# A change to a kernel

A Trainium2 kernel in Tile for eight cores. Each change is traced through the code before it is run; then its result is given, and at the end why.

## The inputs

From the reference program:

~~~python
kernel_name = 'mk_xattn_seq_d1_seqx_r4_2f29ba'
~~~

The reference program's inputs, by name, type and shape, before any split over the cores:

~~~text
x: bfloat16 [8, 256, 512]
ctx_2048: bfloat16 [8, 256, 512]
L0_xattn_ln1_w: bfloat16 [512]
L0_xattn_ln1_b: bfloat16 [512]
L0_xattn_ln2_w: bfloat16 [512]
L0_xattn_ln2_b: bfloat16 [512]
L0_xattn_maa_x: bfloat16 [512]
L0_xattn_maa_w1: bfloat16 [512, 160]
L0_xattn_maa_w2: bfloat16 [5, 32, 512]
L0_xattn_maa_stack: bfloat16 [5, 512]
L0_xattn_time_decay: bfloat16 [512]
L0_xattn_decay_w1: bfloat16 [512, 64]
L0_xattn_decay_w2: bfloat16 [64, 512]
L0_xattn_faaaa: bfloat16 [32, 16]
L0_xattn_Wr: bfloat16 [512, 512]
L0_xattn_Wk: bfloat16 [512, 512]
L0_xattn_Wv: bfloat16 [512, 512]
L0_xattn_Wg: bfloat16 [512, 512]
L0_xattn_Wo: bfloat16 [512, 512]
L0_xattn_gn_w: bfloat16 [512]
L0_xattn_gn_b: bfloat16 [512]
L0_xattn_ffn_maa_k: bfloat16 [512]
L0_xattn_ffn_maa_r: bfloat16 [512]
L0_xattn_ffn_Wk: bfloat16 [512, 512]
L0_xattn_ffn_Wr: bfloat16 [512, 512]
L0_xattn_ffn_Wv: bfloat16 [512, 512]
~~~

## The kernel

This version passes the check below.

~~~python
import concourse.bass as bass
from concourse import mybir
from concourse.libnrt import CoreAddress, get_dma_mask_from_physical, logical_to_physical_core_id
ACT = mybir.ActivationFunctionType
ALU = mybir.AluOpType
ET = mybir.EngineType
BF = mybir.dt.bfloat16
F32 = mybir.dt.float32
PRE = "L0_xattn_"
EPS = 1e-5
NWARM = 10
NWARM2 = 6
def input_shard_spec():
    return {
        "x": (("core_a", "core_b", "hbm"), None, None),
        "ctx_2048": (("core_a", "core_b", "hbm"), None, None),
    }
def kernel(tc, ins, outs):
    nc = tc.nc
    g = {k[len(PRE):]: v for k, v in ins.items() if k.startswith(PRE)}
    x_d, ctx_d, out = ins["x"], ins["ctx_2048"], outs[0]
    V, S, G, T, Y = nc.vector, nc.scalar, nc.gpsimd, nc.tensor, nc.sync
    with (
        tc.sbuf_pool(name="sb", bufs=1) as sb,
        tc.psum_pool(name="pa", bufs=3) as pa,
        tc.psum_pool(name="pt", bufs=2) as pt,
    ):
        def tile(shape, dt, name, **kw):
            return sb.tile(shape, dt, name=name, **kw)
        def big(name):
            return pa.tile([128, 1024], F32, name=name, tag="A")
        def bank(name, shape=(128, 512), dt=F32):
            return pt.tile(list(shape), dt, name=name, tag="T")
        fl = lambda t: t[:].rearrange("p h j t -> p (h j t)")
        q128 = lambda ap: ap.rearrange("(a p) -> a p", p=128)
        def hj(name, dt=BF):
            return tile([128, 2, 4, 128], dt, name)
        def jh(ap):
            return ap.rearrange("p (j h t) -> p h j t", j=4, h=2)
        with tc.manual_schedule(engines={ET.PE, ET.Activation, ET.DVE, ET.Pool, ET.SP}):
            eps = tile([128, 1], F32, "eps")
            dum = tile([128, 1], F32, "dum")
            V.memset(eps[:], EPS)
            S.activation(dum[:], eps[:], ACT.Abs_reciprocal_sqrt)
            x_sb = tile([128, 2, 512], BF, "x_sb")
            xv = x_d[0].rearrange("(h p) e -> p h e", h=2)
            rows1 = tile([20, 128], BF, "rows1")
            rows2 = tile([28, 128], BF, "rows2")
            for h in range(2):
                Y.dma_start(out=x_sb[:, h, :], in_=xv[:, h, :])
            Y.dma_start(out=rows1[0:4, :], in_=q128(g["ln1_w"][:]))
            Y.dma_start(out=rows1[4:8, :], in_=q128(g["ln1_b"][:]))
            Y.dma_start(out=rows1[8:16, :], in_=ctx_d[0, 0:2, :].rearrange("r (a p) -> (r a) p", p=128))
            Y.dma_start(out=rows1[16:20, :], in_=q128(g["maa_x"][:]))
            w1 = tile([128, 4, 160], BF, "w1")
            Y.dma_start(out=w1[:], in_=g["maa_w1"][:, :].rearrange("(a p) f -> p a f", p=128))
            wvn = tile([128, 4, 512], BF, "wvn")
            Y.dma_start(out=wvn[:], in_=g["Wv"][:, :].rearrange("(a p) f -> p a f", p=128))
            m2a = tile([128, 512], BF, "m2a")
            m2b = tile([32, 512], BF, "m2b")
            msta = tile([128, 512], BF, "msta")
            mstb = tile([1, 512], BF, "mstb")
            dw1 = tile([128, 4, 64], BF, "dw1")
            dw2 = tile([65, 512], BF, "dw2")
            Y.dma_start(out=m2a[:], in_=g["maa_w2"][0:4].rearrange("i k e -> (i k) e"))
            Y.dma_start(out=msta[0:128:32, :], in_=g["maa_stack"][0:4, :])
            Y.dma_start(out=dw1[:], in_=g["decay_w1"][:, :].rearrange("(a p) f -> p a f", p=128))
            Y.dma_start(out=dw2[0:64, :], in_=g["decay_w2"][:, :])
            Y.dma_start(out=dw2[64:65, :], in_=g["time_decay"][:].unsqueeze(0))
            WT = {}
            def load_t(n):
                WT[n] = tile([128, 4, 512], BF, "wt_" + n)
                Y.dma_start_transpose(out=WT[n][:], in_=g[n][:, :])
            load_t("Wk")
            load_t("Wr")
            s0 = tile([128, 4, 16], BF, "s0")
            Y.dma_start(out=m2b[:], in_=g["maa_w2"][4])
            Y.dma_start(out=mstb[:], in_=g["maa_stack"][4:5, :])
            Y.dma_start(out=s0[:], in_=ctx_d[0, 2:18, :].flatten().rearrange("(j p d) -> p j d", j=4, p=128))
            load_t("Wg")
            for n, nm in enumerate(["faaaa", "gn_w", "gn_b", "ln2_w", "ln2_b", "ffn_maa_k", "ffn_maa_r"]):
                src = g[nm][:, :].rearrange("(a h) k -> a (h k)", a=4) if nm == "faaaa" else q128(g[nm][:])
                Y.dma_start(out=rows2[4 * n:4 * n + 4, :], in_=src)
            load_t("Wo")
            load_t("ffn_Wk")
            load_t("ffn_Wr")
            load_t("ffn_Wv")
            ident = tile([128, 128], BF, "ident")
            b1 = tile([128, 128], BF, "b1")
            ones = tile([128, 512], BF, "ones")
            V.memset(ones[:], 1.0)
            G.memset(ident[:], 0.0)
            G.affine_select(out=ident[:], in_=ident[:], compare_op=ALU.not_equal, fill=1.0, base=0,
                            pattern=[[-1, 128]], channel_multiplier=1)
            def hot(ap, n):
                for _ in range(n):
                    T.matmul(ap, lhsT=ones[:, 0:128], rhs=ones[:], start=True, stop=True, skip_group_check=True)
            def warm(n, w=512):
                wu = bank("wu")
                for _ in range(n):
                    T.matmul(wu[:, 0:w], lhsT=ones[:, 0:128], rhs=ones[:, 0:w], start=True, stop=True, skip_group_check=True)
            warm(NWARM)
            G.memset(b1[:], 1.0)
            bv = b1[:].rearrange("p (h d) -> p h d", d=16)
            G.affine_select(out=bv, in_=bv, compare_op=ALU.is_ge, fill=0.0, base=0,
                            pattern=[[-16, 8], [0, 16]], channel_multiplier=1)
            G.affine_select(out=bv, in_=bv, compare_op=ALU.is_ge, fill=0.0, base=15,
                            pattern=[[16, 8], [0, 16]], channel_multiplier=-1)
            b16 = tile([128, 128], BF, "b16")
            V.tensor_scalar(b16[:], b1[:], 1.0 / 16, None, ALU.mult)
            cmat = tile([128, 128], BF, "cmat")
            V.tensor_tensor(cmat[:], ident[:], b16[:], ALU.subtract)
            m4 = tile([128, 4], F32, "m4")
            lm_ = tile([128, 1], F32, "lm_")
            m8 = tile([128, 8], F32, "m8")
            V.reduce_sum(m8[:], ident[:].rearrange("p (i c) -> p c i", c=8), axis=mybir.AxisListType.X)
            V.reduce_sum(lm_[:], ident[:, 0:64], axis=mybir.AxisListType.X)
            V.reduce_sum(m4[:], b1[:, 0:128:16].rearrange("p (a v) -> p v a", v=4), axis=mybir.AxisListType.X)
            drep = tile([128, 4, 16, 16], F32, "drep")
            kbe = tile([128, 2, 512], BF, "kbe")
            kbo = tile([128, 2, 512], BF, "kbo")
            dh = tile([65, 256], BF, "dh")
            G.memset(drep[:, :, :, 0:1], 0.0)
            G.memset(kbe[:], 0.0)
            G.memset(kbo[:], 0.0)
            G.memset(dh[64:65, :], 1.0)
            cols1 = tile([128, 20], F32, "cols1")
            ln1w, ln1b, st0, st1 = (lambda j: cols1[:, j:j + 1]), (lambda j: cols1[:, 4 + j:5 + j]), cols1[:, 8:12], cols1[:, 12:16]
            mxc = lambda j: cols1[:, 16 + j:17 + j]
            st_1 = tile([128, 2, 6], F32, "st_1")
            mv_1 = tile([128, 2, 2], F32, "mv_1")
            sd_1 = tile([128, 2], F32, "sd_1")
            z1 = tile([128, 2, 512], BF, "z1")
            lnt = [bank("lnt%d" % i_, (128, 2, 2, 128), BF) for i_ in range(2)]
            def norm_a(src, st, mv, sd, h):
                V.bn_stats(st[:, h, :], src[:, h, :])
                V.bn_aggr(mv[:, h, :], st[:, h, :])
                S.activation(sd[:, h:h + 1], mv[:, h, 1:2], ACT.Abs_reciprocal_sqrt, bias=eps[:, 0:1])
            def norm_b(src, mv, sd, z, h):
                V.tensor_scalar(z[:, h, :], src[:, h, :], mv[:, h, 0:1], sd[:, h:h + 1], ALU.subtract, ALU.mult)
            norm_a(x_sb, st_1, mv_1, sd_1, 0)
            norm_a(x_sb, st_1, mv_1, sd_1, 1)
            tp = big("tp1")
            for h in range(2):
                norm_b(x_sb, mv_1, sd_1, z1, h)
                for j in range(4):
                    T.transpose(lnt[j // 2][:, j % 2, h, :], z1[:, h, 128 * j:128 * j + 128], ident[:])
                if h == 0:
                    T.matmul(tp[:, 0:20], lhsT=rows1[:], rhs=ident[0:20, 0:20], start=True, stop=True)
            V.tensor_copy(cols1[:], tp[:, 0:20])
            S.activation(dum[:], sd_1[:, 1:2], ACT.Tanh)
            ext1 = tile([128, 4, 2, 136], BF, "ext1")
            V.tensor_copy(ext1[:, :, 0, 0:1], st1.unsqueeze(2))
            w1s = tile([128, 4, 160], BF, "w1s")
            for j in (0, 2, 1, 3):
                dst = ext1[:, j, :, 8:136].rearrange("p h (i c) -> p h c i", c=8)
                src = lnt[j // 2][:, j % 2, :, :].rearrange("p h (c i) -> p h c i", c=8)
                if j < 2:
                    V.tensor_scalar(dst, src, ln1w(j), ln1b(j), ALU.mult, ALU.add)
                else:
                    S.activation(dst, src, ACT.Identity, bias=ln1b(j), scale=ln1w(j))
            for j in range(4):
                S.activation(w1s[:, j, :], w1[:, j, :], ACT.Copy, scale=mxc(j))
            V.tensor_copy(ext1[:, :, 0, 1:8], ext1[:, :, 0, 128:135])
            V.tensor_copy(ext1[:, :, 1, 0:1], ext1[:, :, 0, 135:136])
            V.tensor_copy(ext1[:, :, 1, 1:8], ext1[:, :, 1, 128:135])
            xn = ext1[:, :, :, 8:136]
            sx = tile([128, 4, 2, 128], BF, "sx")
            V.tensor_tensor(sx[:], ext1[:, :, :, 0:128], xn, ALU.subtract)
            wvc = tile([128, 4, 512], BF, "wvc")
            for hf in range(2):
                ps = big("wvc%d" % hf)
                for e2 in range(2):
                    e = 2 * hf + e2
                    for a in range(4):
                        T.matmul(ps[:, 512 * e2 + 128 * a:512 * e2 + 128 * a + 128], lhsT=wvn[:, a, 128 * e:128 * e + 128], rhs=cmat[:], start=True, stop=True)
                S.activation(wvc[:, 2 * hf:2 * hf + 2, :], ps[:].rearrange("p (a f) -> p a f", a=2), ACT.Copy)
            xnn = tile([128, 4, 257], BF, "xnn")
            sxn = tile([128, 4, 256], BF, "sxn")
            G.tensor_copy(xnn[:, :, 0:1], st1.unsqueeze(2))
            for h in range(2):
                G.tensor_copy(xnn[:, :, 1 + 128 * h:129 + 128 * h].rearrange("p j (c i) -> p j i c", c=8), xn[:, :, h, :].rearrange("p j (i c) -> p j i c", c=8))
            G.tensor_tensor(sxn[:], xnn[:, :, 0:256], xnn[:, :, 1:257], ALU.subtract)
            warm(NWARM2)
            pxx = bank("pxx")
            pxr = lambda m, mm: pxx[0:mm, 256 * m:256 * m + 256].rearrange("p (h t) -> p h t", h=2)
            mmr = ((0, 128), (128, 32))
            for m, (c0, mm) in enumerate(mmr):
                for j in range(4):
                    T.matmul(pxr(m, mm), lhsT=w1[:, j, c0:c0 + mm], rhs=xn[:, j], start=(m == 0 and j == 0), stop=False, skip_group_check=True)
            for m, (c0, mm) in enumerate(mmr):
                for j in range(4):
                    T.matmul(pxr(m, mm), lhsT=w1s[:, j, c0:c0 + mm], rhs=sx[:, j], start=False, stop=(j == 3), skip_group_check=True)
            xxa = tile([128, 256], BF, "xxa")
            xxb = tile([32, 256], BF, "xxb")
            S.activation(xxa[:], pxx[:, 0:256], ACT.Tanh)
            def lora(specs):
                pss = [big("lora" + nm) for _, nm in specs]
                for j in range(4):
                    for k_ in range(2):
                        for (i, nm), ps in zip(specs, pss):
                            lo = 32 * i if i < 4 else 0
                            mw, mt, xx = (m2a, msta, xxa) if i < 4 else (m2b, mstb, xxb)
                            o = ps[:, 256 * j:256 * j + 256]
                            if k_ == 0:
                                T.matmul(o, lhsT=mt[lo:lo + 1, 128 * j:128 * j + 128], rhs=ones[lo:lo + 1, 0:256], start=True, stop=False, tile_position=(lo, 0))
                            else:
                                T.matmul(o, lhsT=mw[lo:lo + 32, 128 * j:128 * j + 128], rhs=xx[lo:lo + 32, :], start=False, stop=True, tile_position=(lo, 0))
                return pss
            def mix(ps, nm):
                lm = tile([128, 4, 2, 128], BF, "lm" + nm)
                V.tensor_tensor(lm[:].rearrange("p j h t -> p (j h t)"), ps[:], sx[:].rearrange("p j h t -> p (j h t)"), ALU.mult)
                return lm
            def proj(ps, src, w, part, js=range(4)):
                for j in js:
                    for e in range(4):
                        T.matmul(ps[:, 256 * j:256 * j + 256], lhsT=w[:, e, 128 * j:128 * j + 128], rhs=src(e),
                                 start=((part == 0 and j % 2 == 0 and e == 0) or (part == 2 and e == 0)), stop=(part >= 1 and e == 3), skip_group_check=True)
            ex = lambda e: xn[:, e]
            of_ = lambda t: (lambda e: t[:, e, :, :])
            lw, lk = lora([(1, "w"), (0, "k")])
            pd = bank("pd", (64, 256))
            for e in range(4):
                T.matmul(pd[:], lhsT=dw1[:, e, :], rhs=xn[:, e], start=(e == 0), stop=False)
            pk = big("pk")
            proj(pk, ex, WT["Wk"], 0, (0, 1))
            S.activation(xxb[:].rearrange("p (h c i) -> p h i c", h=2, c=8), pxx[0:32, 256:512].rearrange("p (h i c) -> p h i c", h=2, c=8), ACT.Tanh)
            lmw = mix(lw, "w")
            lmk = mix(lk, "k")
            for e in range(4):
                T.matmul(pd[:], lhsT=dw1[:, e, :], rhs=lmw[:, e, :, :], start=False, stop=(e == 3))
            S.activation(dh[0:64, :], pd[:], ACT.Tanh)
            (lr_,) = lora([(3, "r")])
            pw = big("pww")
            for j in range(4):
                T.matmul(pw[:, 256 * j:256 * j + 256], lhsT=dw2[:, 128 * j:128 * j + 128], rhs=dh[:], start=True, stop=True)
            proj(pk, ex, WT["Wk"], 0, (2, 3))
            lmr = mix(lr_, "r")
            proj(pk, of_(lmk), WT["Wk"], 1)
            V.tensor_tensor(lmr[:], lmr[:], xn, ALU.add)
            e1 = hj("e1", F32)
            kt, wt = hj("kt"), hj("wt")
            S.activation(e1[:], jh(pw[:]), ACT.Exp)
            S.activation(kt[:], jh(pk[:]), ACT.Copy)
            (lv_,) = lora([(2, "v")])
            S.activation(fl(wt), fl(e1), ACT.Exp, scale=-1.0)
            pr_ps = big("pr")
            proj(pr_ps, of_(lmr), WT["Wr"], 2)
            ts = tile([128, 960], F32, "ts")
            wl = tile([128, 896], BF, "wl")
            src, off, n = fl(e1), 0, 512
            for _ in range(4):
                pv = src.rearrange("p (m s c) -> p m s c", s=2, c=8)
                dst = ts[:, off:off + n]
                V.tensor_tensor(dst.rearrange("p (m c) -> p m c", c=8), pv[:, :, 0, :], pv[:, :, 1, :], ALU.add)
                src, off, n = dst, off + n, n // 2
            S.activation(wl[:], ts[:, 0:896], ACT.Exp, scale=-1.0)
            lmv = mix(lv_, "v")
            V.tensor_tensor(lmv[:], lmv[:], xn, ALU.add)
            w2, w4, w8 = wl[:, 0:512], wl[:, 512:768], wl[:, 768:896]
            t16 = ts[:, 896:960].rearrange("p (h j c) -> p h j c", h=2, j=4)
            rt = hj("rt")
            S.activation(rt[:], jh(pr_ps[:]), ACT.Copy)
            for hh in range(2):
                S.activation(drep[:, :, :, 1 + 8 * hh:9 + 7 * hh], t16[:, hh, :, 0:8 - hh].unsqueeze(2).to_broadcast([128, 4, 16, 8 - hh]), ACT.Exp, scale=-1.0)
            pn = big("vn")
            for h in range(2):
                for e in range(4):
                    T.matmul(pn[:, 512 * h:512 * h + 512], lhsT=lmv[:, e, h], rhs=wvc[:, e, :], start=(e == 0), stop=(e == 3))
            vz = tile([128, 8, 2, 512], BF, "vz")
            vn = tile([128, 2, 512], BF, "vn")
            S.activation(vn[:].rearrange("p a f -> p (a f)"), pn[:], ACT.Copy)
            def lr(t, l, s):
                return fl(t).rearrange("p (m s i c) -> p m s i c", s=2, i=l, c=8)[:, :, s, :, :]
            def wb(w, l, s):
                return w.rearrange("p (m s c) -> p m s c", s=2, c=8)[:, :, s, :].unsqueeze(2).to_broadcast([128, 64 // l, l, 8])
            kb, rf, rf16 = hj("kb"), hj("rf"), hj("rf16")
            f1 = lambda t, s: lr(t, 1, s).rearrange("p m i c -> p m (i c)")
            V.tensor_copy(f1(kb, 1), f1(kt, 1))
            V.tensor_tensor(f1(kb, 0), f1(kt, 0), f1(wt, 1), ALU.mult)
            V.tensor_tensor(lr(kb, 2, 0), lr(kb, 2, 0), wb(w2, 2, 1), ALU.mult)
            V.tensor_tensor(lr(kb, 4, 0), lr(kb, 4, 0), wb(w4, 4, 1), ALU.mult)
            def kb_transpose(lv):
                tpk = bank("tpk%d" % lv, (128, 2, 512), BF)
                for h in range(2):
                    for j in range(4):
                        T.transpose(tpk[:, h, 128 * j:128 * j + 128], kb[:, h, j, :], ident[:])
                return tpk
            k8n = tile([128, 2, 512], BF, "k8n")
            tpk0 = kb_transpose(0)
            V.tensor_tensor(lr(kb, 8, 0), lr(kb, 8, 0), wb(w8, 8, 1), ALU.mult)
            tpk = kb_transpose(1)
            hv = lambda ap: ap.rearrange("p a (h s d) -> p (a h) s d", s=2, d=16)
            for s, dst in ((0, kbe), (1, kbo)):
                S.activation(hv(dst[:])[:, :, s, :], hv(tpk[:])[:, :, s, :], ACT.Copy)
            for c in (0, 1):
                S.activation(vz[:, c, :, :], vn[:], ACT.Copy, scale=m8[:, c:c + 1])
            for c in range(2, 8):
                V.tensor_scalar(vz[:, c, :, :], vn[:], m8[:, c:c + 1], None, ALU.mult)
            S.activation(k8n[:], tpk0[:], ACT.Copy, scale=lm_[:, 0:1])
            tp = bank("tp2")
            T.matmul(tp[:, 0:28], lhsT=rows2[:, :], rhs=ident[0:28, 0:28], start=True, stop=True)
            (lg,) = lora([(4, "g")])
            lmg = tile([128, 4, 256], BF, "lmg")
            s0m = tile([128, 4], F32, "s0m")
            s0c = tile([128, 4, 16], BF, "s0c")
            V.reduce_sum(s0m[:], s0[:], axis=mybir.AxisListType.X)
            V.scalar_tensor_tensor(s0c[:], s0m[:].unsqueeze(2).to_broadcast([128, 4, 16]), -1.0 / 16, s0[:], ALU.mult, ALU.add)
            cols2 = tile([128, 28], F32, "cols2")
            V.tensor_copy(cols2[:], tp[:, 0:28])
            uc = lambda j: cols2[:, j:j + 1]
            ln2w, ln2b = (lambda j: cols2[:, 12 + j:13 + j]), (lambda j: cols2[:, 16 + j:17 + j])
            mkc, mrc = (lambda j: cols2[:, 20 + j:21 + j]), (lambda j: cols2[:, 24 + j:25 + j])
            gnh = tile([128, 8], F32, "gnh")
            ublk = tile([128, 4, 128], BF, "ublk")
            for j in range(4):
                G.tensor_scalar(ublk[:, j, :], b1[:], uc(j), None, ALU.mult)
            G.tensor_scalar(gnh[:], cols2[:, 4:12], 0.5, None, ALU.mult)
            S.activation(lmg[:].rearrange("p j t -> p (j t)"), lg[:], ACT.Copy)
            G.tensor_tensor(lmg[:], lmg[:], sxn[:], ALU.mult)
            G.tensor_tensor(lmg[:], lmg[:], xnn[:, :, 1:257], ALU.add)
            wsc = {"Wow": WT["Wo"], "Wob": tile([128, 4, 512], BF, "wsWob", tag="wvn")}
            for key, o_ in (("b", 4), ("w", 0)):
                for j in range(4):
                    G.tensor_scalar(wsc["Wo" + key][:, j, :], WT["Wo"][:, j, :], gnh[:, o_ + j:o_ + j + 1], None, ALU.mult)
            pv_ps = big("pv")
            proj(pv_ps, of_(lmv), wvc, 2)
            V.tensor_copy(f1(rf, 0), f1(rt, 0))
            V.tensor_tensor(f1(rf, 1), f1(rt, 1), f1(wt, 0), ALU.mult)
            V.tensor_tensor(lr(rf, 2, 1), lr(rf, 2, 1), wb(w2, 2, 0), ALU.mult)
            V.tensor_tensor(lr(rf, 4, 1), lr(rf, 4, 1), wb(w4, 4, 0), ALU.mult)
            V.tensor_tensor(lr(rf16, 8, 1), lr(rf, 8, 1), wb(w8, 8, 0), ALU.mult)
            sp2 = lambda t: t[:].rearrange("p h j (s t) -> p (h j) s t", s=2)[:, :, 0, :]
            V.tensor_copy(sp2(rf16), sp2(rf))
            vt = hj("vt")
            S.activation(vt[:], jh(pv_ps[:]), ACT.Copy)
            OUT = pa.tile([128, 2, 4, 128], F32, name="OUT", tag="A")
            v8 = lambda t: fl(t).rearrange("p (m n) -> p m n", n=64)
            chain = {1: v8(rt)}
            def band_a(d):
                n = 64 - 8 * d
                pr = tile([128, 16, n], BF, "pr%d" % d, tag="pr%d" % d)
                if d >= 2:
                    gd = tile([128, 16, 64], BF, "gd%d" % d, tag="gd%d" % (d % 3))
                    V.tensor_tensor(gd[:, :, 8 * d:64], chain[d - 1][:, :, 8 * d:64], v8(wt)[:, :, 8:64 - 8 * (d - 1)], ALU.mult)
                    chain[d] = gd[:]
                V.tensor_tensor(pr[:], (chain[d] if d else v8(rt))[:, :, 8 * d:64], v8(kt)[:, :, 0:n], ALU.mult)
                return pr
            def band_s(d, pr):
                n = 64 - 8 * d
                sbv = tile([128, 2, 8 * n], BF, "sbv%d" % d, tag="sbv%d" % d)
                if d >= 4:
                    ps = bank("sb%d" % d)
                    T.matmul(ps[:, 0:16 * n], lhsT=b1[:], rhs=pr[:], start=True, stop=True)
                    S.activation(sbv[:].rearrange("p b x -> p (b x)"), ps[:, 0:16 * n], ACT.Copy)
                    return sbv
                for b in range(2):
                    ps = bank("sb%d%d" % (d, b))
                    if d == 0:
                        for j in range(4):
                            T.matmul(ps[:, 128 * j:128 * j + 128], lhsT=ublk[:, j, :], rhs=pr[:, 8 * b + 2 * j:8 * b + 2 * j + 2, :], start=True, stop=True)
                    else:
                        T.matmul(ps[:, 0:8 * n], lhsT=b1[:], rhs=pr[:, 8 * b:8 * b + 8, :], start=True, stop=True)
                    S.activation(sbv[:, b, :], ps[:, 0:8 * n], ACT.Copy)
                return sbv
            def band_b(d, sbv):
                n = 64 - 8 * d
                md = tile([128, 16, n], BF, "md%d" % d, tag="md%d" % (d % 4))
                V.tensor_tensor(md[:], sbv[:].rearrange("p b (a n) -> p (b a) n", n=n), v8(vt)[:, :, 0:n], ALU.mult)
                for b in range(2):
                    T.matmul(OUT[:, b].rearrange("p j (h n) -> p (j h) n", h=2)[:, :, 8 * d:64],
                             lhsT=ident[:], rhs=md[:, 8 * b:8 * b + 8, :], start=(d == 0), stop=False, skip_group_check=True)
            def state16():
                ps = pa.tile([128, 4, 16, 16], F32, name="st16", tag="A")
                for j in range(4):
                    T.matmul(ps[:, j, :, 0:1], lhsT=ident[:], rhs=s0c[:, j, :].unsqueeze(2), start=True, stop=True)
                    for h in range(2):
                        nn = 8 - h
                        for s, kbx in ((0, kbe), (1, kbo)):
                            for q in range(4):
                                ch = 128 * j + 32 * q
                                T.matmul(ps[32 * q:32 * q + 32, j, :, 1 + 8 * h:1 + 8 * h + nn].rearrange("p d c -> p c d"),
                                         lhsT=kbx[:, h, ch:ch + 32], rhs=vz[:, 0:nn, h, ch + 16 * s:ch + 16 * s + 16],
                                         start=(s == 0), stop=(s == 1), tile_position=(0, 32 * q), skip_group_check=True)
                return ps
            s8 = tile([128, 16, 4, 4, 16], BF, "s8")
            s16 = tile([128, 16, 4, 4, 16], BF, "s16")
            stc = tile([128, 4, 16, 16], BF, "stc")
            def state8(v):
                ps = big("st8%d" % v)
                pv = ps[:].rearrange("p (h j c d) -> p h j c d", h=2, j=4, d=16)
                for h in range(2):
                    for j in range(4):
                        for q in range(2):
                            ch = 128 * j + 64 * q
                            T.matmul(pv[64 * q:64 * q + 64, h, j, :, :], lhsT=k8n[:, h, ch:ch + 64],
                                     rhs=vz[:, :, h, ch + 16 * v:ch + 16 * v + 16], start=True, stop=True, tile_position=(0, 64 * q))
                for h in range(2):
                    S.activation(s8[:, 8 * h:8 * h + 8, :, v, :].rearrange("p c j d -> p j c d"), pv[:, h], ACT.Copy, scale=m4[:, v:v + 1])
            def inter(sx_, rr_, lo, h, c8s):
                for c8 in c8s:
                    for j in range(4):
                        for q in range(2):
                            sl = slice(64 * q, 64 * q + 64)
                            T.matmul(OUT[sl, h, j, lo + c8:128:8], lhsT=sx_[sl, 8 * h + c8, j, :, :].rearrange("p s d -> p (s d)"), rhs=rr_[sl, h, j, lo + c8:128:8],
                                     start=False, stop=(lo == 0 and c8 == 7), tile_position=(64 * q, 64 * q), skip_group_check=True)
            a, sv = {}, {}
            ps16 = state16()
            for d in (0, 1):
                a[d] = band_a(d)
            sv[0] = band_s(0, a[0])
            sv[1] = band_s(1, a[1])
            V.tensor_tensor_scan(stc[:].rearrange("p j d c -> p (j d c)"), drep[:].rearrange("p j d c -> p (j d c)"), ps16[:].rearrange("p j d c -> p (j d c)"), 0.0, ALU.mult, ALU.add)
            state8(0)
            band_b(0, sv[0])
            for p_ in range(4):
                V.tensor_scalar(s16[:, :, :, p_, :].rearrange("p c j d -> p j d c"), stc[:], m4[:, p_:p_ + 1], None, ALU.mult)
            pg = big("pg")
            proj(pg, lambda e: lmg[:, e, :], WT["Wg"], 2)
            gth = tile([128, 1024], BF, "gth")
            S.activation(gth[:], pg[:], ACT.Tanh, scale=0.5)
            state8(1)
            a[2] = band_a(2)
            sv[2] = band_s(2, a[2])
            gn = tile([128, 4, 2, 128], BF, "gn")
            V.scalar_tensor_tensor(gn[:].rearrange("p j h t -> p (j h t)"), gth[:], 1.0, pg[:], ALU.add, ALU.mult)
            inter(s16, rf16, 0, 0, range(8))
            a[3] = band_a(3)
            state8(2)
            sv[3] = band_s(3, a[3])
            a[4] = band_a(4)
            a[5] = band_a(5)
            band_b(1, sv[1])
            band_b(2, sv[2])
            sv[4] = band_s(4, a[4])
            sv[5] = band_s(5, a[5])
            state8(3)
            a[6] = band_a(6)
            a[7] = band_a(7)
            sv[6] = band_s(6, a[6])
            sv[7] = band_s(7, a[7])
            inter(s16, rf16, 0, 1, range(8))
            S.activation(dum[:], gth[:, 0:1], ACT.Abs_reciprocal_sqrt, bias=eps[:, 0:1], scale=0.0)
            for d in (3, 4, 5):
                band_b(d, sv[d])
            px = big("px")
            for h in range(2):
                for e in range(4):
                    T.matmul(px[:, 512 * h:512 * h + 512], lhsT=gn[:, e, h, :], rhs=wsc["Wob"][:, e, :], start=(e == 0), stop=False)
            inter(s8, rf, 64, 0, range(8))
            for d in (6, 7):
                band_b(d, sv[d])
            inter(s8, rf, 64, 1, range(8))
            x1 = tile([128, 2, 512], BF, "x1")
            st_2 = tile([128, 2, 6], F32, "st_2")
            mv_2 = tile([128, 2, 2], F32, "mv_2")
            sd_2 = tile([128, 2], F32, "sd_2")
            z2 = tile([128, 2, 512], BF, "z2")
            ext2 = tile([128, 4, 257], BF, "ext2")
            V.tensor_copy(ext2[:, :, 0:1], st0.unsqueeze(2))
            sx2 = tile([128, 4, 256], BF, "sx2")
            yT = [tile([128, 4, 128], BF, "yT%d" % h) for h in range(2)]
            sq, sd, og, pv2 = {}, {}, {}, {}
            nat = lambda t: t.rearrange("p j (c i) -> p j i c", c=8)
            prm = lambda t: t.rearrange("p j (i c) -> p j i c", c=8)
            pkk = big("pkk")
            for h in range(2):
                sq[h] = tile([128, 512], BF, "sq%d" % h)
                sd[h] = tile([128, 4, 128], BF, "sdv%d" % h)
                og[h] = tile([128, 4, 128], BF, "og%d" % h)
                S.activation(sq[h][:], OUT[:, h].rearrange("p j t -> p (j t)"), ACT.Square)
                V.tensor_tensor(nat(og[h][:]), prm(OUT[:, h]), nat(gn[:, :, h]), ALU.mult)
                pv2[h] = bank("pvar%d" % h)
                hot(pkk[:, 0:512], 3 - h)
                T.matmul(pv2[h][:], lhsT=b16[:], rhs=sq[h][:], start=True, stop=True)
            hot(pkk[:, 0:512], 5)
            for h in range(2):
                S.activation(sd[h][:].rearrange("p j t -> p (j t)"), pv2[h][:], ACT.Abs_reciprocal_sqrt, bias=eps[:, 0:1])
                V.tensor_tensor(nat(yT[h][:]), nat(og[h][:]), prm(sd[h][:]), ALU.mult)
                for e in range(4):
                    T.matmul(px[:, 512 * h:512 * h + 512], lhsT=yT[h][:, e, :], rhs=wsc["Wow"][:, e, :], start=False, stop=(e == 3))
            th_ = tile([128, 2, 512], BF, "th_")
            fm = tile([128, 2, 512], BF, "fm")
            mine = [tile([128, 512], BF, "mine%d" % h) for h in range(2)]
            every_ = tile([128, 2, 8, 512], BF, "every", tag="vz")
            every = [every_[:, h] for h in range(2)]
            l2 = {}
            def ln2_a(h):
                V.tensor_tensor(x1[:, h, :], px[:, 512 * h:512 * h + 512], x_sb[:, h, :], ALU.add)
                norm_a(x1, st_2, mv_2, sd_2, h)
                norm_b(x1, mv_2, sd_2, z2, h)
                l2[h] = [bank("l2%d%d" % (h, i_), (128, 2, 128), BF) for i_ in range(2)]
                for j in range(4):
                    T.transpose(l2[h][j // 2][:, j % 2, :], z2[:, h, 128 * j:128 * j + 128], ident[:])
            def ln2_b(h):
                sl = slice(128 * h, 128 * h + 128)
                for j in (0, 2, 1, 3):
                    dst = ext2[:, j, 1 + 128 * h:129 + 128 * h]
                    if j < 2:
                        V.tensor_scalar(dst, l2[h][j // 2][:, j % 2, :], ln2w(j), ln2b(j), ALU.mult, ALU.add)
                    else:
                        S.activation(dst, l2[h][j // 2][:, j % 2, :], ACT.Identity, bias=ln2b(j), scale=ln2w(j))
                V.tensor_tensor(sx2[:, :, sl], ext2[:, :, sl], ext2[:, :, 1 + 128 * h:129 + 128 * h], ALU.subtract)
            kk = {}
            xkr = {}
            def ffn_x(h, n_, mc):
                sl = slice(128 * h, 128 * h + 128)
                xkr[h, n_] = tile([128, 4, 128], BF, "x%s%d" % (n_, h))
                for e in range(4):
                    V.scalar_tensor_tensor(xkr[h, n_][:, e, :], sx2[:, e, sl], mc(e), ext2[:, e, 1 + 128 * h:129 + 128 * h], ALU.mult, ALU.add)
            def ffn_k(h):
                for j in range(4):
                    o = pkk[:, 512 * h + 128 * j:512 * h + 128 * j + 128]
                    for e in range(4):
                        T.matmul(o, lhsT=WT["ffn_Wk"][:, e, 128 * j:128 * j + 128], rhs=xkr[h, "k"][:, e, :], start=(e == 0), stop=(e == 3))
            def ffn_kk(h):
                rl = tile([128, 512], BF, "rl%d" % h)
                S.activation(rl[:], pkk[:, 512 * h:512 * h + 512], ACT.Relu)
                kk[h] = tile([128, 4, 128], BF, "kk%d" % h)
                V.tensor_tensor(kk[h][:].rearrange("p j t -> p (j t)"), rl[:], rl[:], ALU.mult)
            def ffn_r(h):
                for e in range(4):
                    T.matmul(prr[:, 512 * h:512 * h + 512], lhsT=xkr[h, "r"][:, e, :], rhs=WT["ffn_Wr"][:, e, :], start=(e == 0), stop=(e == 3))
                S.activation(th_[:, h, :], prr[:, 512 * h:512 * h + 512], ACT.Tanh, scale=0.5)
            def ffn_th(h):
                V.tensor_scalar(th_[:, h, :], th_[:, h, :], 0.5, 0.5, ALU.mult, ALU.add)
            def ffn_b1(h):
                for e in range(4):
                    T.matmul(pf[:, 512 * h:512 * h + 512], lhsT=kk[h][:, e, :], rhs=WT["ffn_Wv"][:, e, :], start=(e == 0), stop=(e == 3))
            def ffn_b2(h):
                V.tensor_tensor(fm[:, h, :], th_[:, h, :], pf[:, 512 * h:512 * h + 512], ALU.mult)
                V.tensor_tensor(mine[h][:], fm[:, h, :], x1[:, h, :], ALU.add)
            hot(pkk[:, 0:512], 10)
            ln2_a(0)
            hot(pkk[:, 0:512], 6)
            ln2_b(0)
            ffn_x(0, "k", mkc)
            ffn_k(0)
            ln2_a(1)
            ln2_b(1)
            ffn_kk(0)
            pf = big("pf")
            hot(pf[:, 0:512], 2)
            ffn_b1(0)
            ffn_x(0, "r", mrc)
            prr = big("prr")
            ffn_r(0)
            ffn_x(1, "k", mkc)
            ffn_k(1)
            ffn_th(0)
            ffn_b2(0)
            ffn_kk(1)
            ffn_x(1, "r", mrc)
            ffn_r(1)
            ffn_b1(1)
            ffn_th(1)
            ffn_b2(1)
        with tc.collective(replica_groups=[list(range(8))], shared_outs=[every[0], every[1]], sems=2) as cc:
            for arm in tc.SwitchCoreId([ET.Pool, ET.SP], n=128):
                me_l = arm.logical
                rank = me_l % 8
                base = me_l - rank
                to0 = [get_dma_mask_from_physical(logical_to_physical_core_id(base + r, 0), logical_to_physical_core_id(base, 0)) for r in range(8)]
                if rank:
                    peer = CoreAddress.from_physical(logical_to_physical_core_id(base, 0))
                    for h in range(2):
                        cc.remote_dma(every[h][:, rank, :], mine[h][:], remote_sem=cc.sems[h], pid=peer.pnc, routing_id=peer.rid, dma_engine_mask=to0[rank])
                else:
                    cc.wait_entry_barrier(synchronizes=[])
                    for h in range(2):
                        o = out[:, 128 * h:128 * h + 128, :].rearrange("b p e -> p b e")
                        Y.dma_start(out=o[:, 0], in_=mine[h][:])
                        cc.wait_inc(cc.sems[h], sum(bin(m).count("1") for m in to0[1:]), acquire=[every[h]])
                        Y.dma_start(out=o[:, 1:8], in_=every[h][:, 1:8])
~~~

## The check

Each version is built for the chip and then run in the instruction-level simulator with its race detector on. The run must end, and the outputs must be finite and agree with the reference within bounds. A version can fail by a data race, a semaphore race, a deadlock, NaN or inf, wrong values, a read of memory that it has not written, or a refusal by the build. The simulator fills memory that was never written with NaN and refuses most reads of bytes that still belong to an earlier tile. Tile gives a tile its slot at its first write; tiles of one tag take their slots in the order in which the code first writes them, while other ready work may be reordered; a deadlock over slots is found when the kernel is built.

## Change 1, to the kernel above

~~~diff
--- before.py
+++ after.py
@@ -8,8 +8,7 @@
 F32 = mybir.dt.float32
 PRE = "L0_xattn_"
 EPS = 1e-5
-NWARM = 10
-NWARM2 = 6
+NWARM = 8
 def input_shard_spec():
     return {
         "x": (("core_a", "core_b", "hbm"), None, None),
@@ -181,19 +180,17 @@
             for h in range(2):
                 G.tensor_copy(xnn[:, :, 1 + 128 * h:129 + 128 * h].rearrange("p j (c i) -> p j i c", c=8), xn[:, :, h, :].rearrange("p j (i c) -> p j i c", c=8))
             G.tensor_tensor(sxn[:], xnn[:, :, 0:256], xnn[:, :, 1:257], ALU.subtract)
-            warm(NWARM2)
-            pxx = bank("pxx")
-            pxr = lambda m, mm: pxx[0:mm, 256 * m:256 * m + 256].rearrange("p (h t) -> p h t", h=2)
-            mmr = ((0, 128), (128, 32))
-            for m, (c0, mm) in enumerate(mmr):
-                for j in range(4):
-                    T.matmul(pxr(m, mm), lhsT=w1[:, j, c0:c0 + mm], rhs=xn[:, j], start=(m == 0 and j == 0), stop=False, skip_group_check=True)
-            for m, (c0, mm) in enumerate(mmr):
-                for j in range(4):
-                    T.matmul(pxr(m, mm), lhsT=w1s[:, j, c0:c0 + mm], rhs=sx[:, j], start=False, stop=(j == 3), skip_group_check=True)
+            pxa = bank("pxa")
+            pxr = lambda t, mm: t[0:mm, 0:256].rearrange("p (h t) -> p h t", h=2)
+            def pre_lora(ps, c0, mm):
+                for j in range(4):
+                    T.matmul(pxr(ps, mm), lhsT=w1[:, j, c0:c0 + mm], rhs=xn[:, j], start=(j == 0), stop=False)
+                for j in range(4):
+                    T.matmul(pxr(ps, mm), lhsT=w1s[:, j, c0:c0 + mm], rhs=sx[:, j], start=False, stop=(j == 3))
+            pre_lora(pxa, 0, 128)
             xxa = tile([128, 256], BF, "xxa")
             xxb = tile([32, 256], BF, "xxb")
-            S.activation(xxa[:], pxx[:, 0:256], ACT.Tanh)
+            S.activation(xxa[:], pxa[:, 0:256], ACT.Tanh)
             def lora(specs):
                 pss = [big("lora" + nm) for _, nm in specs]
                 for j in range(4):
@@ -219,31 +216,32 @@
             ex = lambda e: xn[:, e]
             of_ = lambda t: (lambda e: t[:, e, :, :])
             lw, lk = lora([(1, "w"), (0, "k")])
+            (lr_,) = lora([(3, "r")])
+            lmw = mix(lw, "w")
+            lmk = mix(lk, "k")
+            V.tensor_tensor(lmk[:], lmk[:], xn, ALU.add)
             pd = bank("pd", (64, 256))
             for e in range(4):
                 T.matmul(pd[:], lhsT=dw1[:, e, :], rhs=xn[:, e], start=(e == 0), stop=False)
-            pk = big("pk")
-            proj(pk, ex, WT["Wk"], 0, (0, 1))
-            S.activation(xxb[:].rearrange("p (h c i) -> p h i c", h=2, c=8), pxx[0:32, 256:512].rearrange("p (h i c) -> p h i c", h=2, c=8), ACT.Tanh)
-            lmw = mix(lw, "w")
-            lmk = mix(lk, "k")
             for e in range(4):
                 T.matmul(pd[:], lhsT=dw1[:, e, :], rhs=lmw[:, e, :, :], start=False, stop=(e == 3))
             S.activation(dh[0:64, :], pd[:], ACT.Tanh)
-            (lr_,) = lora([(3, "r")])
+            pxb = bank("pxb")
+            pre_lora(pxb, 128, 32)
             pw = big("pww")
             for j in range(4):
                 T.matmul(pw[:, 256 * j:256 * j + 256], lhsT=dw2[:, 128 * j:128 * j + 128], rhs=dh[:], start=True, stop=True)
-            proj(pk, ex, WT["Wk"], 0, (2, 3))
+            S.activation(xxb[:].rearrange("p (h c i) -> p h i c", h=2, c=8), pxb[0:32, 0:256].rearrange("p (h i c) -> p h i c", h=2, c=8), ACT.Tanh)
+            pk = big("pk")
+            proj(pk, of_(lmk), WT["Wk"], 2)
             lmr = mix(lr_, "r")
-            proj(pk, of_(lmk), WT["Wk"], 1)
             V.tensor_tensor(lmr[:], lmr[:], xn, ALU.add)
             e1 = hj("e1", F32)
             kt, wt = hj("kt"), hj("wt")
             S.activation(e1[:], jh(pw[:]), ACT.Exp)
-            S.activation(kt[:], jh(pk[:]), ACT.Copy)
             (lv_,) = lora([(2, "v")])
             S.activation(fl(wt), fl(e1), ACT.Exp, scale=-1.0)
+            S.activation(kt[:], jh(pk[:]), ACT.Copy)
             pr_ps = big("pr")
             proj(pr_ps, of_(lmr), WT["Wr"], 2)
             ts = tile([128, 960], F32, "ts")
@@ -259,6 +257,22 @@
             V.tensor_tensor(lmv[:], lmv[:], xn, ALU.add)
             w2, w4, w8 = wl[:, 0:512], wl[:, 512:768], wl[:, 768:896]
             t16 = ts[:, 896:960].rearrange("p (h j c) -> p h j c", h=2, j=4)
+            tp = bank("tp2")
+            T.matmul(tp[:, 0:28], lhsT=rows2[:, :], rhs=ident[0:28, 0:28], start=True, stop=True)
+            cols2 = tile([128, 28], F32, "cols2")
+            V.tensor_copy(cols2[:], tp[:, 0:28])
+            uc = lambda j: cols2[:, j:j + 1]
+            ln2w, ln2b = (lambda j: cols2[:, 12 + j:13 + j]), (lambda j: cols2[:, 16 + j:17 + j])
+            mkc, mrc = (lambda j: cols2[:, 20 + j:21 + j]), (lambda j: cols2[:, 24 + j:25 + j])
+            gnh = tile([128, 8], F32, "gnh")
+            ublk = tile([128, 4, 128], BF, "ublk")
+            for j in range(4):
+                G.tensor_scalar(ublk[:, j, :], b1[:], uc(j), None, ALU.mult)
+            G.tensor_scalar(gnh[:], cols2[:, 4:12], 0.5, None, ALU.mult)
+            wsc = {"Wow": WT["Wo"], "Wob": tile([128, 4, 512], BF, "wsWob", tag="wvn")}
+            for key, o_ in (("b", 4), ("w", 0)):
+                for j in range(4):
+                    G.tensor_scalar(wsc["Wo" + key][:, j, :], WT["Wo"][:, j, :], gnh[:, o_ + j:o_ + j + 1], None, ALU.mult)
             rt = hj("rt")
             S.activation(rt[:], jh(pr_ps[:]), ACT.Copy)
             for hh in range(2):
@@ -293,38 +307,20 @@
             hv = lambda ap: ap.rearrange("p a (h s d) -> p (a h) s d", s=2, d=16)
             for s, dst in ((0, kbe), (1, kbo)):
                 S.activation(hv(dst[:])[:, :, s, :], hv(tpk[:])[:, :, s, :], ACT.Copy)
-            for c in (0, 1):
+            for c in (0,):
                 S.activation(vz[:, c, :, :], vn[:], ACT.Copy, scale=m8[:, c:c + 1])
-            for c in range(2, 8):
+            for c in range(1, 8):
                 V.tensor_scalar(vz[:, c, :, :], vn[:], m8[:, c:c + 1], None, ALU.mult)
             S.activation(k8n[:], tpk0[:], ACT.Copy, scale=lm_[:, 0:1])
-            tp = bank("tp2")
-            T.matmul(tp[:, 0:28], lhsT=rows2[:, :], rhs=ident[0:28, 0:28], start=True, stop=True)
             (lg,) = lora([(4, "g")])
             lmg = tile([128, 4, 256], BF, "lmg")
             s0m = tile([128, 4], F32, "s0m")
             s0c = tile([128, 4, 16], BF, "s0c")
             V.reduce_sum(s0m[:], s0[:], axis=mybir.AxisListType.X)
             V.scalar_tensor_tensor(s0c[:], s0m[:].unsqueeze(2).to_broadcast([128, 4, 16]), -1.0 / 16, s0[:], ALU.mult, ALU.add)
-            cols2 = tile([128, 28], F32, "cols2")
-            V.tensor_copy(cols2[:], tp[:, 0:28])
-            uc = lambda j: cols2[:, j:j + 1]
-            ln2w, ln2b = (lambda j: cols2[:, 12 + j:13 + j]), (lambda j: cols2[:, 16 + j:17 + j])
-            mkc, mrc = (lambda j: cols2[:, 20 + j:21 + j]), (lambda j: cols2[:, 24 + j:25 + j])
-            gnh = tile([128, 8], F32, "gnh")
-            ublk = tile([128, 4, 128], BF, "ublk")
-            for j in range(4):
-                G.tensor_scalar(ublk[:, j, :], b1[:], uc(j), None, ALU.mult)
-            G.tensor_scalar(gnh[:], cols2[:, 4:12], 0.5, None, ALU.mult)
             S.activation(lmg[:].rearrange("p j t -> p (j t)"), lg[:], ACT.Copy)
             G.tensor_tensor(lmg[:], lmg[:], sxn[:], ALU.mult)
             G.tensor_tensor(lmg[:], lmg[:], xnn[:, :, 1:257], ALU.add)
-            wsc = {"Wow": WT["Wo"], "Wob": tile([128, 4, 512], BF, "wsWob", tag="wvn")}
-            for key, o_ in (("b", 4), ("w", 0)):
-                for j in range(4):
-                    G.tensor_scalar(wsc["Wo" + key][:, j, :], WT["Wo"][:, j, :], gnh[:, o_ + j:o_ + j + 1], None, ALU.mult)
-            pv_ps = big("pv")
-            proj(pv_ps, of_(lmv), wvc, 2)
             V.tensor_copy(f1(rf, 0), f1(rt, 0))
             V.tensor_tensor(f1(rf, 1), f1(rt, 1), f1(wt, 0), ALU.mult)
             V.tensor_tensor(lr(rf, 2, 1), lr(rf, 2, 1), wb(w2, 2, 0), ALU.mult)
@@ -333,7 +329,6 @@
             sp2 = lambda t: t[:].rearrange("p h j (s t) -> p (h j) s t", s=2)[:, :, 0, :]
             V.tensor_copy(sp2(rf16), sp2(rf))
             vt = hj("vt")
-            S.activation(vt[:], jh(pv_ps[:]), ACT.Copy)
             OUT = pa.tile([128, 2, 4, 128], F32, name="OUT", tag="A")
             v8 = lambda t: fl(t).rearrange("p (m n) -> p m n", n=64)
             chain = {1: v8(rt)}
@@ -386,17 +381,16 @@
             s8 = tile([128, 16, 4, 4, 16], BF, "s8")
             s16 = tile([128, 16, 4, 4, 16], BF, "s16")
             stc = tile([128, 4, 16, 16], BF, "stc")
-            def state8(v):
-                ps = big("st8%d" % v)
-                pv = ps[:].rearrange("p (h j c d) -> p h j c d", h=2, j=4, d=16)
-                for h in range(2):
+            def state8(h, v2):
+                ps = big("st8%d%d" % (h, v2))
+                for v in (2 * v2, 2 * v2 + 1):
+                    pv = ps[:, 512 * (v % 2):512 * (v % 2) + 512].rearrange("p (j c d) -> p j c d", j=4, d=16)
                     for j in range(4):
                         for q in range(2):
                             ch = 128 * j + 64 * q
-                            T.matmul(pv[64 * q:64 * q + 64, h, j, :, :], lhsT=k8n[:, h, ch:ch + 64],
+                            T.matmul(pv[64 * q:64 * q + 64, j, :, :], lhsT=k8n[:, h, ch:ch + 64],
                                      rhs=vz[:, :, h, ch + 16 * v:ch + 16 * v + 16], start=True, stop=True, tile_position=(0, 64 * q))
-                for h in range(2):
-                    S.activation(s8[:, 8 * h:8 * h + 8, :, v, :].rearrange("p c j d -> p j c d"), pv[:, h], ACT.Copy, scale=m4[:, v:v + 1])
+                    S.activation(s8[:, 8 * h:8 * h + 8, :, v, :].rearrange("p c j d -> p j c d"), pv, ACT.Copy, scale=m4[:, v:v + 1])
             def inter(sx_, rr_, lo, h, c8s):
                 for c8 in c8s:
                     for j in range(4):
@@ -406,50 +400,52 @@
                                      start=False, stop=(lo == 0 and c8 == 7), tile_position=(64 * q, 64 * q), skip_group_check=True)
             a, sv = {}, {}
             ps16 = state16()
+            pv_ps = big("pv")
+            proj(pv_ps, of_(lmv), wvc, 2)
             for d in (0, 1):
                 a[d] = band_a(d)
+            V.tensor_tensor_scan(stc[:].rearrange("p j d c -> p (j d c)"), drep[:].rearrange("p j d c -> p (j d c)"), ps16[:].rearrange("p j d c -> p (j d c)"), 0.0, ALU.mult, ALU.add)
             sv[0] = band_s(0, a[0])
+            S.activation(vt[:], jh(pv_ps[:]), ACT.Copy)
             sv[1] = band_s(1, a[1])
-            V.tensor_tensor_scan(stc[:].rearrange("p j d c -> p (j d c)"), drep[:].rearrange("p j d c -> p (j d c)"), ps16[:].rearrange("p j d c -> p (j d c)"), 0.0, ALU.mult, ALU.add)
-            state8(0)
             band_b(0, sv[0])
             for p_ in range(4):
                 V.tensor_scalar(s16[:, :, :, p_, :].rearrange("p c j d -> p j d c"), stc[:], m4[:, p_:p_ + 1], None, ALU.mult)
+            state8(0, 0)
+            for d in (2, 3):
+                a[d] = band_a(d)
+            state8(0, 1)
+            sv[2] = band_s(2, a[2])
             pg = big("pg")
             proj(pg, lambda e: lmg[:, e, :], WT["Wg"], 2)
             gth = tile([128, 1024], BF, "gth")
             S.activation(gth[:], pg[:], ACT.Tanh, scale=0.5)
-            state8(1)
-            a[2] = band_a(2)
-            sv[2] = band_s(2, a[2])
+            inter(s16, rf16, 0, 0, range(8))
+            sv[3] = band_s(3, a[3])
+            band_b(1, sv[1])
+            band_b(2, sv[2])
+            for d in (4, 5):
+                a[d] = band_a(d)
             gn = tile([128, 4, 2, 128], BF, "gn")
             V.scalar_tensor_tensor(gn[:].rearrange("p j h t -> p (j h t)"), gth[:], 1.0, pg[:], ALU.add, ALU.mult)
-            inter(s16, rf16, 0, 0, range(8))
-            a[3] = band_a(3)
-            state8(2)
-            sv[3] = band_s(3, a[3])
-            a[4] = band_a(4)
-            a[5] = band_a(5)
-            band_b(1, sv[1])
-            band_b(2, sv[2])
+            inter(s8, rf, 64, 0, range(8))
             sv[4] = band_s(4, a[4])
             sv[5] = band_s(5, a[5])
-            state8(3)
-            a[6] = band_a(6)
-            a[7] = band_a(7)
+            band_b(3, sv[3])
+            for d in (6, 7):
+                a[d] = band_a(d)
             sv[6] = band_s(6, a[6])
             sv[7] = band_s(7, a[7])
-            inter(s16, rf16, 0, 1, range(8))
+            state8(1, 0)
+            state8(1, 1)
             S.activation(dum[:], gth[:, 0:1], ACT.Abs_reciprocal_sqrt, bias=eps[:, 0:1], scale=0.0)
-            for d in (3, 4, 5):
+            for d in (4, 5, 6, 7):
                 band_b(d, sv[d])
             px = big("px")
             for h in range(2):
                 for e in range(4):
                     T.matmul(px[:, 512 * h:512 * h + 512], lhsT=gn[:, e, h, :], rhs=wsc["Wob"][:, e, :], start=(e == 0), stop=False)
-            inter(s8, rf, 64, 0, range(8))
-            for d in (6, 7):
-                band_b(d, sv[d])
+            inter(s16, rf16, 0, 1, range(8))
             inter(s8, rf, 64, 1, range(8))
             x1 = tile([128, 2, 512], BF, "x1")
             st_2 = tile([128, 2, 6], F32, "st_2")
@@ -487,7 +483,9 @@
             l2 = {}
             def ln2_a(h):
                 V.tensor_tensor(x1[:, h, :], px[:, 512 * h:512 * h + 512], x_sb[:, h, :], ALU.add)
+            def ln2_s(h):
                 norm_a(x1, st_2, mv_2, sd_2, h)
+            def ln2_z(h):
                 norm_b(x1, mv_2, sd_2, z2, h)
                 l2[h] = [bank("l2%d%d" % (h, i_), (128, 2, 128), BF) for i_ in range(2)]
                 for j in range(4):
@@ -503,11 +501,11 @@
                 V.tensor_tensor(sx2[:, :, sl], ext2[:, :, sl], ext2[:, :, 1 + 128 * h:129 + 128 * h], ALU.subtract)
             kk = {}
             xkr = {}
-            def ffn_x(h, n_, mc):
+            def ffn_x(h, n_, mc, E=V):
                 sl = slice(128 * h, 128 * h + 128)
                 xkr[h, n_] = tile([128, 4, 128], BF, "x%s%d" % (n_, h))
                 for e in range(4):
-                    V.scalar_tensor_tensor(xkr[h, n_][:, e, :], sx2[:, e, sl], mc(e), ext2[:, e, 1 + 128 * h:129 + 128 * h], ALU.mult, ALU.add)
+                    E.scalar_tensor_tensor(xkr[h, n_][:, e, :], sx2[:, e, sl], mc(e), ext2[:, e, 1 + 128 * h:129 + 128 * h], ALU.mult, ALU.add)
             def ffn_k(h):
                 for j in range(4):
                     o = pkk[:, 512 * h + 128 * j:512 * h + 128 * j + 128]
@@ -515,45 +513,44 @@
                         T.matmul(o, lhsT=WT["ffn_Wk"][:, e, 128 * j:128 * j + 128], rhs=xkr[h, "k"][:, e, :], start=(e == 0), stop=(e == 3))
             def ffn_kk(h):
                 rl = tile([128, 512], BF, "rl%d" % h)
-                S.activation(rl[:], pkk[:, 512 * h:512 * h + 512], ACT.Relu)
+                S.activation(rl[:], pkk[:, 512 * h:512 * h + 512], ACT.Relu, scale=0.5 ** 0.5)
                 kk[h] = tile([128, 4, 128], BF, "kk%d" % h)
                 V.tensor_tensor(kk[h][:].rearrange("p j t -> p (j t)"), rl[:], rl[:], ALU.mult)
             def ffn_r(h):
                 for e in range(4):
                     T.matmul(prr[:, 512 * h:512 * h + 512], lhsT=xkr[h, "r"][:, e, :], rhs=WT["ffn_Wr"][:, e, :], start=(e == 0), stop=(e == 3))
                 S.activation(th_[:, h, :], prr[:, 512 * h:512 * h + 512], ACT.Tanh, scale=0.5)
-            def ffn_th(h):
-                V.tensor_scalar(th_[:, h, :], th_[:, h, :], 0.5, 0.5, ALU.mult, ALU.add)
             def ffn_b1(h):
                 for e in range(4):
                     T.matmul(pf[:, 512 * h:512 * h + 512], lhsT=kk[h][:, e, :], rhs=WT["ffn_Wv"][:, e, :], start=(e == 0), stop=(e == 3))
             def ffn_b2(h):
-                V.tensor_tensor(fm[:, h, :], th_[:, h, :], pf[:, 512 * h:512 * h + 512], ALU.mult)
+                V.scalar_tensor_tensor(fm[:, h, :], th_[:, h, :], 1.0, pf[:, 512 * h:512 * h + 512], ALU.add, ALU.mult)
                 V.tensor_tensor(mine[h][:], fm[:, h, :], x1[:, h, :], ALU.add)
             hot(pkk[:, 0:512], 10)
             ln2_a(0)
+            ln2_s(0)
+            ln2_a(1)
+            ln2_z(0)
+            ln2_s(1)
             hot(pkk[:, 0:512], 6)
             ln2_b(0)
+            ln2_z(1)
             ffn_x(0, "k", mkc)
+            ffn_x(0, "r", mrc, G)
             ffn_k(0)
-            ln2_a(1)
             ln2_b(1)
+            ffn_x(1, "k", mkc)
+            ffn_x(1, "r", mrc, G)
             ffn_kk(0)
+            prr = big("prr")
             pf = big("pf")
-            hot(pf[:, 0:512], 2)
+            ffn_r(0)
             ffn_b1(0)
-            ffn_x(0, "r", mrc)
-            prr = big("prr")
-            ffn_r(0)
-            ffn_x(1, "k", mkc)
             ffn_k(1)
-            ffn_th(0)
+            ffn_kk(1)
             ffn_b2(0)
-            ffn_kk(1)
-            ffn_x(1, "r", mrc)
             ffn_r(1)
             ffn_b1(1)
-            ffn_th(1)
             ffn_b2(1)
         with tc.collective(replica_groups=[list(range(8))], shared_outs=[every[0], every[1]], sems=2) as cc:
             for arm in tc.SwitchCoreId([ET.Pool, ET.SP], n=128):
~~~

### Trace

1. The diff, hunk by hunk.
- `NWARM` goes from 10 to 8; `NWARM2` and its `warm` call go.
- `pxx` (one bank, two column halves) becomes `pxa` and `pxb`, two tag-T tiles filled by `pre_lora`.
- `lora` for "r" moves up; `lmk` gets `+xn`; `pk` becomes one part-2 `proj`; the `kt` copy moves after `wt`.
- `tp2`, `cols2`, `ublk`, `gnh` and `wsc` move ahead of `rt`.
- `vz` row 1 goes from ScalarE to VectorE; the `pv` projection moves after `state16`, and the `vt` copy after `sv[0]`.
- `state8(v)` becomes `state8(h, v2)`, with one v per bank.
- The band and inter order changes.
- `ln2_a` is split in three; `ffn_x` gains an engine argument, with GpSimd for "r"; the 0.5 of the sigmoid moves into the Relu scale; `prr` is written before `pf`; `hot(pf…)` goes.

2. Names. `NWARM2` and `pxx` have no remaining reader. `cols2`, `uc`, `mkc`, `ln2w`, `gnh` and `wsc` are now defined earlier than all their uses. `prr` and `pf` are assigned before `ffn_r(0)` and `ffn_b1(0)` run. `s0c` is still written before `state16`. No name is missing.

3. Do `pxa` and `pxb` accumulate correctly? The first matmul of each has `start=(j == 0)`, then seven accumulate, with stop on the last. Each tile has a bank to itself while it is in use, so neither start clears bits that the other's group still needs. The old form needed a single start because both shared a bank. `pxb` covers partitions 0:32, columns 0:256, and the `xxb` Tanh reads exactly `pxb[0:32, 0:256]`. `xxb` is first read by `lora([(4, "g")])`, emitted later. Sound.

4. Tag T has 2 slots. First writes run `wu`, `lnt0`, `lnt1`, `pxa`, `pd`, `pxb`, `tp2`, `tpk0`, `tpk1`, then the `sb` tiles. `pxb` needs `pxa` back: the `xxa` Tanh precedes it. `tp2` needs `pd`: the `dh` Tanh precedes. `tpk0` needs `pxb`: the `xxb` Tanh precedes. `tpk1` needs `tp2`: `V.tensor_copy(cols2[:], tp[:, 0:28])` stands ahead of the `kb` work on the same queue. The `sb` tiles wait for the `k8n`, `kbe` and `kbo` copies, none of which needs a band result. No cycle.

5. Tag A has 3 slots; is there a cycle?
- `loraw`, `lorak` and `lorar` fill all three after the `wvc` copies. `pww` takes `loraw`'s slot after `mix(lw)`, and `pk` takes `lorak`'s.
- `lorav` takes `lorar`'s after `mix(lr_)`, which needs no later PE work. `pr` follows the `e1` read of `pww`; `vn` follows `kt`.
- `lorag`, `st16` and `pv` follow the reads of `lorav`, `pr` and `vn`.
- `OUT` takes `lorag`'s slot at `band_b(0)`. `st800` takes `st16`'s after the scan; `st801` takes `pv`'s after `vt`.
- `pg` follows the copies of `st800`; `st810` follows those of `st801`; `st811` needs `gth` and `gn`, both emitted before it.
- `px` follows `st810`, and `pkk` follows `st811`. `OUT` is read out, so `prr` fits. `pf` needs `px`, whose last reader `ln2_a(1)` is emitted well before `ffn_b1(0)`.
Every release is emitted before the write that needs it.

6. The new engine orders. ScalarE runs `sv[0]`, `vt`, `sv[1]`, the `s8` copies, `sv[2]`, `gth`, `sv[3]`. `vt` needs the `pv` matmuls, which PE issues before `band_s(0)`. VectorE runs bands 0 and 1, the scan, `md0`, `s16`, bands 2 and 3, `md1`, `md2`, bands 4 and 5, `gn`, `md3`. `gn` waits for `gth`, which waits for `pg`, which waits for `lmg` on GpSimd. `lmg` now follows the `wsc` scaling, whose inputs are `WT["Wo"]` and `gnh`; neither depends on `lmg`. It closes.

7. `Wob` uses tag `wvn`, earlier than before. The last readers of `wvn` are the `wvc` matmuls, which wait only on `cmat` and the load. Tile holds the GpSimd write until they finish.

8. `pk` with part 2: start at e=0 for each j. For j=1 the start clears bits of the bank j=0 used, but j=0 had its four matmuls already, and only bits are cleared, as the Trainium skill's PSUM page states. The sum is Wk times (lmk+xn), equal to the two former parts apart from a bf16 rounding.

9. `state8(h, v2)`: for h=0, v2=1, v=2 writes columns 0:512 and v=3 writes 512:1024. `pv` has shape [128,4,8,16], matching `s8[:, 0:8, :, v, :]` permuted to [128,4,8,16]. ScalarE reads bank 0 while PE writes bank 1, so banks differ. Each matmul starts and stops by itself. Last trip h=1, v=3 fills rows 8:16. `inter(s8, rf, 64, 0, …)` reads rows 0:8, all four v, written by `state8(0,0)` and `state8(0,1)`. The h=1 reads follow `state8(1,1)`.

10. `OUT` in the new order: only `band_b(0)` starts, on all 512 columns of both banks, before any `inter`. All later additions commute; bands 1 to 7 and four `inter` calls are each present once. An early stop has no effect on the bits.

11. Tail. `l210` needs `l200`'s slot, and `ln2_b(0)` reads both first tiles before `ln2_z(1)`. `norm_a` for h=1 reads `x1` after `ln2_a(1)`. `ffn_k(1)` writes bank 1 of `pkk`, and `ffn_kk(0)` reads bank 0. Algebra: Relu with scale √0.5, squared, gives half of relu²; times (tanh+1) equals the sigmoid product. Correct.

12. Is `E.scalar_tensor_tensor` on GpSimd legal? `sx2`, `cols2`, `ext2` and the output are all SBUF, so the no-PSUM rule holds; mult and add are ordinary. The Trainium skill does not say whether this instruction is refused there. GpSimd reads `ext2` columns 1:129 for h=0 while `ln2_b(1)` writes 129:257: disjoint. `xkr` for "r" has its own tile per h, and `ffn_r` waits on it. `every` on tag `vz` still follows the last `state8` read. Removing `hot(pf…)` drops only dummy writes; `ffn_b1` starts each bank itself.

13. Weighing. No slot cycle, lost wait or wrong index was found. The riskiest new access is the GpSimd `scalar_tensor_tensor`, with operands legal in memory but instruction support unconfirmed; a refusal by the build would come first. The riskiest slot access is `pf`, closed by the read of `px` in `ln2_a(1)`. The forecast is a pass.

Verdict before the run: it passes the check (chance of passing: 77 in 100).

### Result

The version was refused by the build.

~~~text
ValueError: I-1165: Engine Pool is invalid for TensorScalarPtr instruction. Must be DVE. A scalar_tensor_tensor runs only on the Vector engine (DVE), and the compiler refuses the program. Use nc.vector.scalar_tensor_tensor
~~~

## Trying a fix

The message rejects one instruction: a TensorScalarPtr issued on Engine Pool, which is the form a `scalar_tensor_tensor` takes and which only DVE may run. `E.scalar_tensor_tensor(...)` in `ffn_x` reaches Pool through the new calls `ffn_x(0, "r", mrc, G)` and `ffn_x(1, "r", mrc, G)`. Each call emits it for four values of `e`, so eight instructions share the fault. Step 12 raised the question and step 13 weighed it as unconfirmed. The other `scalar_tensor_tensor` calls stand on `V`. The repair has to supply sx2 * mrc + ext2 on Pool in forms Pool accepts. `G.tensor_scalar` with a column operand and `G.tensor_tensor` both stood in the passing kernel. Splitting the call inside `ffn_x` cures both trips and keeps the "r" work off VectorE, which passing `V` would not.

~~~diff
--- before.py
+++ after.py
@@ -506,5 +506,9 @@
                 xkr[h, n_] = tile([128, 4, 128], BF, "x%s%d" % (n_, h))
                 for e in range(4):
-                    E.scalar_tensor_tensor(xkr[h, n_][:, e, :], sx2[:, e, sl], mc(e), ext2[:, e, 1 + 128 * h:129 + 128 * h], ALU.mult, ALU.add)
+                    if E is V:
+                        V.scalar_tensor_tensor(xkr[h, n_][:, e, :], sx2[:, e, sl], mc(e), ext2[:, e, 1 + 128 * h:129 + 128 * h], ALU.mult, ALU.add)
+                    else:
+                        E.tensor_scalar(xkr[h, n_][:, e, :], sx2[:, e, sl], mc(e), None, ALU.mult)
+                        E.tensor_tensor(xkr[h, n_][:, e, :], xkr[h, n_][:, e, :], ext2[:, e, 1 + 128 * h:129 + 128 * h], ALU.add)
             def ffn_k(h):
                 for j in range(4):
~~~

Pool now receives only `tensor_scalar` and `tensor_tensor` on SBUF operands, the forms already used for `gnh` and `lmg`. Tile orders the product before the in-place sum. The product gains one bf16 rounding, small beside the rounding of the result. No tile or slot is added. What remains is a fault the early refusal hid, in the reordered bands or the tags A and T; a recount of both found no cycle. Chance of passing: 86 in 100.

The patched version passed the check.

The run confirms the split of the "r" work on Pool: the build accepts it, values stay within bounds, and the rest of change 1 passes in the simulator; it was not run on a chip. The fault is cured, giving up the fused form, with no offload undone. "The forms already used for `gnh`" is inexact: `gnh` multiplies by 0.5; the column operand stood in `ublk` and `wsc`. After the patch no `scalar_tensor_tensor` is on `G`.

## Why change 1 failed

The rule comes from the build's message: a `scalar_tensor_tensor` belongs to the Vector engine alone, wherever its operands lie. `sx2`, `cols2` and `ext2` all lie in SBUF, and that does not help. In the passing kernel above `ffn_x` took no engine and its line read `V.scalar_tensor_tensor`, so the "r" calls were within the rule.

On a chip. The build refuses this version, so no program exists and nothing reaches a chip.

The trace in hindsight. Step 12 went wrong. It reached the right line and asked the right question, then answered with memory legality: operands in SBUF, "mult and add are ordinary". Step 13 even named it the riskiest access, yet the forecast of a pass treated that open point as probably harmless.

The printed code held a hint, though no proof: every `scalar_tensor_tensor` of the earlier kernel (`s0c`, `gn`, `ffn_x`) is on `V`, while `G` issues only `memset`, `affine_select`, `tensor_copy`, `tensor_tensor` and `tensor_scalar`. The change was thus the first use of that instruction on Pool. Support for `tensor_scalar` with a column operand there did not carry over to the fused form, but it did carry the patched version, which issues the multiply and the add apart.

Step 5 holds: `prr` and `pf` need the slots of `OUT` and `px`, and both tiles are read out in the code before `ffn_r(0)` and `ffn_b1(0)` write.

To carry over. When a change moves an instruction to another engine, check that this engine accepts that very instruction, apart from whether it can reach the operands' memory; `scalar_tensor_tensor` is accepted only on the Vector engine, while a `tensor_scalar` with a column operand followed by a `tensor_tensor` also builds on GpSimd.
